# A change to a kernel

A Trainium2 kernel in raw Bass. Each change is traced through the code before it is run; then its result is given, and at the end why.

## The inputs

The reference program's inputs, by name, type and shape:

~~~text
L0_attn_a_x: float32 [4, 512, 256]
L0_attn_a_log_decay: float32 [16]
L0_attn_a_Wq: float32 [256, 256]
L0_attn_a_Wk: float32 [256, 256]
L0_attn_a_Wv: float32 [256, 256]
L0_attn_a_Wo: float32 [256, 256]
L0_attn_a_Wg1: float32 [256, 16]
L0_attn_a_Wg2: float32 [16, 256]
L0_attn_a_norm_w: float32 [256]
L0_attn_b_Wq: float32 [256, 256]
L0_attn_b_Wk: float32 [256, 64]
L0_attn_b_Wv: float32 [256, 64]
L0_attn_b_Wout: float32 [256, 256]
L0_ffn_gate_weight: float32 [32, 256]
L0_ffn_gate_up_proj: float32 [32, 192, 256]
L0_ffn_down_proj: float32 [32, 256, 96]
~~~

## The kernel

This version passes the check below. Parts that the changes do not touch are left out, as marked.

~~~python
from contextlib import ExitStack, contextmanager
import concourse.bass as bass
import numpy as np
from concourse import mybir
F32 = mybir.dt.float32
F32R = mybir.dt.float32r
I32 = mybir.dt.int32
U32 = mybir.dt.uint32
ALU = mybir.AluOpType
ACT = mybir.ActivationFunctionType
AX = mybir.AxisListType
P = 128
B, N, D = 4, 512, 256
TT = N // P
NT = B * TT
KD = D // P
H, HD = 16, 16
KV = 4
# ... lines 19 to 24 stand in the diff
ROOM = NT * P + P
# ... lines 26 to 39 stand in the diff
@contextmanager
def signals(nc):
    given = []
    def sem(name):
        given.append(nc.alloc_semaphore(name))
        return given[-1]
# ... lines 46 to 53 left out
class Placer:
    def __init__(self, area, use):
        self.area, self.use, self.at = area, use, area.start
    def take(self, name, shape, dt):
        size = int(np.prod(shape[1:])) * 4
        v = self.area.nc.alloc_sbuf_tensor_at(f"{self.use}_{name}", shape, dt, offset=self.at)
        self.at += (size + 31) // 32 * 32
        assert self.at <= self.area.end
        return v
def loaded_parts(nc, ctx, name, shape):
    hi = ctx.enter_context(nc.sbuf_tensor(f"{name}_hi", shape, F32R))
    area = Area(nc, ctx, f"{name}_area", int(np.prod(shape[1:])))
# ... lines 66 to 72 left out
    def settle(self):
        self.eng.wait_ge(self.sem, self.base + self.n)
# ... lines 75 to 79 left out
def product(nc, out, stationary, moving, start, stop):
    pairs = [(s, m, sp, mp) for s, m in zip(stationary, moving) for sp, mp in PASSES]
    for i, (s, m, sp, mp) in enumerate(pairs):
        last = nc.tensor.matmul(out, s.hi if sp == "hi" else s.lo, m.hi if mp == "hi" else m.lo,
# ... lines 84 to 86 left out
def lightning(nc, X, ident, ps, d, routing, xs_dram, tables_loaded, first_loads, x_loaded):
# ... lines 88 to 96 left out
    with ExitStack() as ctx:
        signal = ctx.enter_context(signals(nc))
        def sb(n, shape, dt=F32):
            return ctx.enter_context(nc.sbuf_tensor(f"a_{n}", shape, dt))
        def sem(n):
            return signal(f"a_{n}")
        def parts(n, shape):
# ... lines 104 to 116 left out
        left = sb("left", [P, 1])
# ... lines 118 to 179 left out
        def first(b):
            return isinstance(b, int) and b == 0
        def last(b):
# ... lines 183 to 208 left out
        def split_loaded(eng, loads, loaded):
            eng.wait_ge(loaded, 16 * len(loads))
            for w, raw, _ in loads:
                nc.scalar.copy(w.hi[:, :, :], raw[:, :, :]).then_inc(w_hi_done, 1)
# ... lines 213 to 374 left out
        def _(act):
            def project(s, g, h):
# ... lines 377 to 389 left out
                if s == 4:
                    act.wait_ge(g1_ready, g + 1)
                    nc.scalar.copy(g1[:, :], front[:, 0:W]).then_inc(g1_sb, 1)
# ... lines 393 to 404 left out
            def finish(n, q, b):
                c = TT * b + n
                if q == 0 and exists(c - 1):
# ... lines 408 to 410 left out
                    nc.scalar.copy(o_t[:, (n - 1) % 2, :], ps[:, bank_o, :]).then_inc(o_sb, 1)
# ... lines 412 to 440 left out
            for s in range(STEPS_AHEAD):
                project(s, 0, 0)
                if s == 1:
# ... lines 444 to 451 left out
                    nc.scalar.activation(chunk_decay[:, :], ld_rows[:, :], ACT.Exp,
                                         scale=float(P)).then_inc(decay_raw, 1)
# ... lines 454 to 460 left out
        def _(pool):
            def mask(u, b):
# ... lines 463 to 470 left out
                rows = head_rows[:, (q % 2) * 4:(q % 2) * 4 + 4][:, :, None].broadcast_to([P, 4, P])
                nc.gpsimd.tensor_tensor(q_mask[:, q % 2, :, :], src, rows, ALU.mult).then_inc(mask_ready, 1)
            def finish(n, q, b):
# ... lines 474 to 481 left out
                if q == 2 and exists(c - 1):
# ... lines 483 to 485 left out
                    nc.gpsimd.tensor_tensor(sq[:, :], og[:, (n - 1) % 2, :], og[:, (n - 1) % 2, :],
                                            ALU.mult).then_inc(sq_ready, 1)
# ... lines 488 to 515 left out
        def _(dve):
# ... lines 517 to 527 left out
            def decayed(n, b):
# ... lines 529 to 533 left out
                nc.vector.tensor_tensor(k_dec[:, n % 2, :].rearrange("p (h e) -> p h e", e=HD),
                                        k_tok[:, n, :].rearrange("p (h e) -> p h e", e=HD),
                                        k_decay[:, :, None].broadcast_to([P, H, HD]),
                                        ALU.mult).then_inc(dec_ready, 1)
                nc.vector.tensor_tensor(q_dec[:, n % 2, :, :], q_t[:, :, n * P:(n + 1) * P], q_decay[:, :, :],
                                        ALU.mult).then_inc(dec_ready, 1)
            def weigh(u, b):
                q = u % QUADS
                dve.wait_ge(score_ready, UNITS * b + u + 1)
                nc.vector.tensor_tensor(weights[:, q % 2, :, :],
                                        ps[:, bank_s + q % 2, :].rearrange("p (j c) -> p j c", j=4),
                                        decay[:, 4 * q:4 * q + 4, :], ALU.mult).then_inc(weight_ready, 1)
# ... lines 546 to 566 left out
            def finish(n, q, b):
# ... lines 568 to 572 left out
                if q == 2 and exists(c - 3):
                    dve.wait_ge(y_ready, c - 2)
                    x = X[:, bass.ds(c - 3, 1), :]
                    nc.vector.tensor_tensor(x, x, ps[:, bank_y, D:2 * D][:, None, :], ALU.add).then_inc(y_added, 1)
                if q == 1 and exists(c - 1):
# ... lines 578 to 582 left out
                    nc.vector.tensor_tensor(og[:, (n - 1) % 2, :].rearrange("p (h e) -> p h e", e=HD), src,
                                            gate[:, (n - 1) % TT, :].rearrange("p (h e) -> p h e", e=HD),
                                            ALU.mult).then_inc(og_ready, 1)
                if q == 2 and exists(c - 2):
                    rows = og[:, n % 2, :].rearrange("p (h e) -> p h e", e=HD)
                    dve.wait_ge(rrms_ready, 2 * (c - 1))
                    nc.vector.tensor_tensor(rows, rows, rrms[:, :, None].broadcast_to([P, H, HD]),
                                            ALU.mult).then_inc(scaled, 1)
# ... lines 591 to 593 left out
                    nc.vector.tensor_tensor(og_norm[:, :], og[:, n % 2, :], norm_w[:, :], ALU.mult).then_inc(normed, 1)
                if q == 3 and exists(c - 1):
                    dve.wait_ge(sq_ready, c)
                    nc.vector.tensor_reduce(ss[:, :], sq[:, :].rearrange("p (h e) -> p h e", e=HD),
                                            AX.X, ALU.add).then_inc(ss_ready, 1)
# ... lines 599 to 601 left out
                    nc.vector.tensor_scalar(ms[:, :], ss[:, :], 1.0 / HD, 1e-5, ALU.mult, ALU.add).then_inc(ms_ready, 1)
# ... lines 603 to 638 left out
            nc.vector.tensor_scalar(k_left[:, :], ld_heads[:, :], left[:, 0:1], None,
                                    ALU.mult).then_inc(k_left_done, 1)
            dve.wait_ge(decay_raw, 2)
            nc.vector.tensor_tensor(decay[:, :, :], decay[:, :, :], causal[:, None, :].broadcast_to([P, H, P]),
                                    ALU.mult).then_inc(decay_done, 1)
# ... lines 644 to 649 left out
class Norm:
    def __init__(self, nc, take, signal, name, xn, tiles=TT):
        def sb(n, shape):
            return take(f"{name}_{n}", shape, F32)
# ... lines 654 to 656 left out
        self.steps = 2 * tiles + 1
# ... lines 658 to 670 left out
    def statistics(self, eng, steps, f, x):
# ... lines 672 to 679 left out
        nc.vector.tensor_tensor(self.var_eps[:, :], self.mean_var[:, :, 1], self.eps[:, :],
                                ALU.add).then_inc(self.var_ready, 1)
# ... lines 682 to 685 left out
    def scale(self, eng, f, x):
# ... lines 687 to 689 left out
        for t in range(self.tiles):
            self.nc.vector.tensor_scalar(self.xn[:, t, :], x[:, t, :], self.mean_var[:, t, 0:1],
                                         self.rstd[:, t:t + 1], ALU.subtract, ALU.mult).then_inc(self.xn_ready, 1)
# ... lines 693 to 698 left out
    def high(self, eng, f, k, xt, bank):
        eng.wait_ge(self.turned, KD * f + k + 1)
        self.nc.scalar.copy(xt.hi[:, k, :], bank[:, 0:self.tiles * P]).then_inc(self.hi_ready, 1)
# ... lines 702 to 707 left out
class Tables:
    def __init__(self, nc, sb):
# ... lines 710 to 714 left out
        self.shift = sb("shift", [P, 1])
        self.dummy = sb("dummy_row", [P, 1])
        self.first = sb("first", [P, E])
        self.expert = sb("expert", [P, CLASSES * E])
        self.first_row = sb("first_row", [P, E])
        self.carry = sb("carry", [P, E])
        self.whole = sb("whole", [P, NT])
        self.part = sb("part", [P, NT])
        self.slot = sb("slot", [P, TT])
class Routing:
# ... lines 725 to 731 stand in the diff
        def sem(n):
            return signal(f"{name}_{n}")
        self.nc, self.X, self.ident, self.tables = nc, X, ident, tables
        self.rows, self.xt, self.tab, self.pads, self.index = rows, xt, tab, pads, index
        self.stats = sb("stats", [P, TT, 6])
        self.mean_var = sb("mean_var", [P, TT, 2])
# ... lines 738 to 741 left out
        self.shift = sb("shift", [P, TT, E])
        self.ex = sb("ex", [P, TT, E])
        self.den = sb("den", [P, TT])
        self.rden = sb("rden", [P, TT])
        self.prob = sb("prob", [P, TT, E + TOPK])
        self.best = sb("best", [P, TT, TOPK])
        self.total = sb("total", [P, TT])
        self.total_c = sb("total_c", [P, TT])
        self.rtotal = sb("rtotal", [P, TT])
# ... lines 751 to 766 stand in the diff
        self.placed8 = self.cum
        self.count = sb("count", [P, 2, E])
        self.real = sb("real", [P, 2, E])
        self.full = sb("full", [P, E, NT])
        self.nth = self.full[:, 0:TT * E // NT, :].rearrange("p (t a) b -> p t (a b)", t=TT)
        self.covered = sb("covered", [P, CLASSES, E])
# ... lines 773 to 788 left out
        self.const_set, self.root_ready = sem("const_set"), sem("root_ready")
        self.var_ready, self.rstd_ready, self.xn_ready = sem("var_ready"), sem("rstd_ready"), sem("xn_ready")
        self.turned, self.xt_ready = sem("turned"), sem("xt_ready")
        self.logit_ready, self.shifted, self.exp_done = sem("logit_ready"), sem("shifted"), sem("exp_done")
        self.chosen_ready, self.pos_ready, self.index_ready = sem("chosen_ready"), sem("pos_ready"), sem("index_ready")
        self.counted, self.listed = sem("counted"), sem("listed")
# ... lines 795 to 804 stand in the diff
    def exponent(self, pool):
        self.nc.gpsimd.memset(self.root[:, :], -0.5).then_inc(self.root_ready, 1)
        pool.wait_ge(self.root_ready, 1)
    def x_rows(self, f):
        return self.rows[:, f % self.RINGS, :, :]
    def gpsimd(self, pool, step, f):
        if step == 1:
            pool.wait_ge(self.var_ready, f + 1)
# ... lines 813 to 819 stand in the diff
            xs, bass.IndirectOffsetOnAxis(self.index[:, f, t, r:r + 1].bitcast(U32), 0),
            self.x_rows(f)[:, t, :], None, bounds_check=STORED - 1, oob_is_err=True).then_inc(self.scattered[f], 16)
    def tensor(self, pe, step, f, banks):
        nc, ps = self.nc, banks
        if step in (4, 5):
            k = step - 4
# ... lines 826 to 835 left out
        if step == 6:
            pe.wait_ge(self.xt_ready, KD * (f + 1))
            for t in range(TT):
                for k in range(KD):
                    ins = nc.tensor.matmul(ps[2][:, t * E:(t + 1) * E], self.xt[:, k, t * P:(t + 1) * P],
                                           self.tables.w_r[:, k, :], start=(k == 0), stop=(k == KD - 1))
            ins.then_inc(self.logit_ready, 1)
        if step == 11:
            pe.wait_ge(self.chosen_ready, f + 1)
            out = ps[3][:, 0:TT * E]
            nc.tensor.matmul(out, self.tables.upper[:, :], self.chosen[:, :, :], start=True, stop=False)
            nc.tensor.matmul(out, self.tables.ones[:, :], self.before[:, 0:TT, :], start=False, stop=True)
            nc.tensor.matmul(ps[3][:, TT * E:(TT + 1) * E], self.tables.ones[:, :], self.before[:, TT, :],
                             start=True, stop=True)
            nc.tensor.matmul(ps[3][:, (TT + 1) * E:(TT + 2) * E], self.tables.ones[:, :], self.before[:, TT // 2, :],
                             start=True, stop=True).then_inc(self.pos_ready, 1)
    def scalar(self, act, step, f, banks):
        nc = self.nc
        if step in (4, 5):
            k = step - 4
            act.wait_ge(self.turned, KD * f + k + 1)
            nc.scalar.copy(self.xt[:, k, :], banks[k]).then_inc(self.xt_ready, 1)
        if step == 7:
            act.wait_ge(self.shifted, f + 1)
            nc.scalar.activation(self.ex[:, :, :], self.shift[:, :, :], ACT.Exp).then_inc(self.exp_done, 1)
    def vector(self, dve, step, f, banks):
        nc, tables = self.nc, self.tables
        steps = Steps(dve, self.vec)
        steps.n = self.vec_n
        def each(v, n):
            return v[:, :, None].broadcast_to([P, TT, n])
        if step == 0:
# ... lines 868 to 873 left out
            nc.vector.tensor_scalar(self.var_eps[:, :], self.mean_var[:, :, 1], 1e-5, None,
                                    ALU.add).then_inc(self.var_ready, 1)
        if step == 2:
            dve.wait_ge(self.rstd_ready, f + 1)
            if f >= self.RINGS:
                dve.wait_ge(self.scattered[f - self.RINGS], 16 * self.ALL)
            rows = self.x_rows(f)
            for t in range(TT):
                nc.vector.tensor_scalar(rows[:, t, 0:D], self.X[:, f * TT + t, :], self.mean_var[:, t, 0:1],
                                        self.rstd[:, t:t + 1], ALU.subtract, ALU.mult).then_inc(self.xn_ready, 1)
        if step == 6:
# ... lines 885 to 888 left out
            nc.vector.tensor_tensor(self.shift[:, :, :], logit, each(self.top, E),
                                    ALU.subtract).then_inc(self.shifted, 1)
        if step == 7:
            dve.wait_ge(self.const_set, self.CONSTANTS)
            dve.wait_ge(self.exp_done, f + 1)
            steps(nc.vector.tensor_reduce(self.den[:, :], self.ex[:, :, :], AX.X, ALU.add))
            steps.settle()
            steps(nc.vector.reciprocal(self.rden[:, :], self.den[:, :]))
            steps.settle()
            steps(nc.vector.tensor_tensor(self.prob[:, :, 0:E], self.ex[:, :, :], each(self.rden, E), ALU.mult))
            steps.settle()
            for t in range(TT):
                steps(nc.vector.max(self.best[:, t, :], self.prob[:, t, 0:E]))
# ... lines 902 to 914 stand in the diff
                                              ALU.add))
                if t < TT - 1:
                    steps.settle()
            steps.settle()
            nc.vector.tensor_reduce(self.total[:, :], self.best[:, :, :], AX.X,
                                    ALU.add).then_inc(self.chosen_ready, 1)
        if step == 9:
# ... lines 922 to 926 left out
            steps(nc.vector.tensor_tensor(self.renorm[:, :, :], self.best[:, :, :], each(self.rtotal, TOPK),
                                          ALU.mult))
            steps.settle()
            steps(nc.vector.tensor_tensor_scan(self.nth.rearrange("p t e -> p (t e)"),
                                               self.ones8[:, 0:TT * E],
                                               self.chosen[:, :, :].rearrange("p t e -> p (t e)"), 0.0, ALU.mult,
                                               ALU.add))
            for t in range(TT):
# ... lines 935 to 952 stand in the diff
                steps(nc.vector.match_replace(self.rest[:, t, :], self.key[:, t, :], self.prob[:, t, :], 0.0))
            steps.settle()
            steps(nc.vector.reciprocal(self.rmass[:, :], self.mass_c[:, :]))
            steps(nc.vector.tensor_tensor(self.found[:, :, :], self.prob[:, :, 0:E], self.rest[:, :, 0:E],
                                          ALU.subtract))
            steps.settle()
            steps(nc.vector.tensor_tensor(self.x_rows(f)[:, :, D:D + E], self.found[:, :, :], each(self.rmass, E),
                                          ALU.mult))
        if step == 12:
            dve.wait_ge(self.pos_ready, f + 1)
            steps.settle()
            steps(nc.vector.tensor_tensor(self.place[:, :, :], banks[3][:, 0:TT * E].rearrange("p (t e) -> p t e", e=E),
                                          self.chosen[:, :, :], ALU.mult))
            nc.vector.tensor_copy(self.count[:, :, :],
                                  banks[3][:, TT * E:(TT + 2) * E].rearrange("p (c e) -> p c e", e=E)
                                  ).then_inc(self.counted, 1)
            steps.settle()
# ... lines 970 to 976 stand in the diff
            self.count_tiles(dve, f)
        for n, (after, tiles) in enumerate(PHASES):
            if after == f and step in (13, 14):
                self.list_tiles(dve, step, n, tiles)
    def tiles_of(self, steps, dst, count, least):
        nc = self.nc
        steps(nc.vector.tensor_tensor(self.full[:, :, :], count[:, :, None].broadcast_to([P, E, NT]),
                                      least[:, None, :].broadcast_to([P, E, NT]), ALU.is_ge))
        steps.settle()
        steps(nc.vector.tensor_reduce(dst, self.full[:, :, :], AX.X, ALU.add))
        steps.settle()
    def count_tiles(self, dve, f):
        nc, tables = self.nc, self.tables
        steps = Steps(dve, self.lst)
        steps.n = self.lst_n
        dve.wait_ge(self.counted, f + 1)
        steps(nc.vector.tensor_tensor(self.real[:, :, :], self.count[:, :, :],
                                      tables.first_row[:, None, :].broadcast_to([P, 2, E]), ALU.subtract))
        steps.settle()
        if f < B - 1:
            self.tiles_of(steps, self.covered[:, f - 1, :], self.real[:, 0, :], tables.part)
            self.tiles_of(steps, self.whole[:, :], self.real[:, 0, :], tables.whole)
        else:
            self.tiles_of(steps, self.covered[:, f - 1, :], self.real[:, 1, :], tables.part)
            self.tiles_of(steps, self.covered[:, f, :], self.real[:, 0, :], tables.part)
        self.lst_n = steps.n
    def list_tiles(self, dve, step, n, tiles):
        nc, tables = self.nc, self.tables
        steps = Steps(dve, self.lst)
        steps.n = self.lst_n
        final = n == len(PHASES) - 1
        Q = (1, 2, CLASSES)[n]
# ... lines 1009 to 1011 left out
        def each(v, q=Q):
            return v[:, None, :].broadcast_to([P, q, E])
# ... lines 1014 to 1036 left out
        if step == 14:
# ... lines 1038 to 1042 left out
            steps(nc.vector.scalar_tensor_tensor(out=self.ahead[:, 0:Q, :], in0=self.ahead[:, 0:Q, :], scalar=float(P),
                                                 in1=each(tables.first), op0=ALU.mult, op1=ALU.add))
            steps.settle()
            steps(nc.vector.tensor_tensor(flat(self.own_row), flat(self.own), flat(self.ahead), ALU.mult))
            steps(nc.vector.tensor_tensor(flat(self.le), flat(self.own), tables.expert[:, 0:Q * E], ALU.mult))
            steps(nc.vector.tensor_reduce(self.valid[:, :], flat(self.own), AX.X, ALU.add))
            steps.settle()
            steps(nc.vector.tensor_reduce(self.row[:, :], flat(self.own_row), AX.X, ALU.add))
            steps(nc.vector.tensor_reduce(self.eid[:, :], flat(self.le), AX.X, ALU.add))
            steps.settle()
            steps(nc.vector.scalar_tensor_tensor(out=self.row[:, :], in0=self.valid[:, :], scalar=tables.shift[:, 0:1],
                                                 in1=self.row[:, :], op0=ALU.mult, op1=ALU.add))
            if final:
                steps(nc.vector.tensor_scalar(self.pads[:, :], self.count[:, 0, :], -1.0, None, ALU.add))
            else:
                steps(nc.vector.tensor_scalar(flat(self.used), flat(self.since), -1.0, float(tiles), ALU.mult, ALU.add))
# ... lines 1059 to 1061 left out
                for q in range(Q):
                    steps(nc.vector.scalar_tensor_tensor(out=self.done_tiles[:, :], in0=self.used[:, q, :], scalar=0.0,
                                                         in1=self.done_tiles[:, :], op0=ALU.max, op1=ALU.add))
                    steps.settle()
            steps.settle()
            steps(nc.vector.tensor_copy(self.tab[:, n, 0:1], self.eid[:, :]))
            nc.vector.tensor_tensor(self.tab[:, n, 1:2], self.row[:, :], tables.dummy[:, :], ALU.add).then_inc(self.listed, 1)
        self.lst_n = steps.n
    def wait_tiles(self, eng, n):
# ... lines 1071 to 1077 stand in the diff
        self.loaded = [sem(f"loaded{i}") for i in range(self.RING)]
        self.folded, self.added = sem("folded"), sem("added")
    def at(self, u):
        return (u - TILES // 2) % RESULTS
    def wait_free(self, eng, u):
        if u >= RESULTS:
            eng.wait_ge(self.scattered[self.at(u)], 32 * (u // RESULTS))
    def wait_scattered(self, eng, pairs):
        for u in range(max(0, pairs - RESULTS), pairs):
            eng.wait_ge(self.scattered[self.at(u)], 32 * (u // RESULTS + 1))
    def scatter(self, pool, u):
        i = self.at(u)
# ... lines 1090 to 1107 stand in the diff
def experts(nc, ident, ps, name, routing, w_gu, w_d, xs_dram, results, steps_at, scatters_at, results_at, loads_at,
            adds_at, out_rows, wait_weights):
    RING = 8
    PAIRS = TILES // 2
    LAST = len(PHASES) - 1
    GU = 2 * INTER
# ... lines 1114 to 1120 stand in the diff
            return ctx.enter_context(nc.sbuf_tensor(f"{name}_{n}", shape, dt))
        def sem(n):
            return signal(f"{name}_{n}")
        xs = sb("xs", [P, RING, 2, ROW])
        xts = sb("xts", [P, 2, 2 * KD * P])
        gate = sb("gate", [P, 2, 2, INTER])
        h = sb("h", [P, 2, 2, P])
        hts = sb("hts", [P, 2, 2 * P])
        loaded = [sem(f"loaded{i}") for i in range(RING)]
# ... lines 1130 to 1135 left out
        starts = [sum(tiles for _, tiles in PHASES[:n]) for n in range(len(PHASES))]
        assert nc.sbuf_base <= RESULTS_AT
# ... lines 1138 to 1148 left out
        def _(sp):
            def load(i):
                u, j = i // 2, i % 2
                n, at = place(i)
                if at == 0:
                    routing.wait_tiles(sp, n)
                    for f in range(PHASES[n][0] + 1):
                        sp.wait_ge(routing.scattered[f], 16 * routing.ALL)
                    if n == LAST:
                        sp.wait_ge(pads_stored, 16 * E)
                if j == 0 and u >= RING:
                    sp.wait_ge(y_ready, u - RING + 1)
# ... lines 1161 to 1163 left out
                sp.dma_start(xs[:, u % RING, j, :], xs_dram[bass.ds(row, P), :]).then_inc(loaded[u % RING], 16)
            def store_pads(first, count):
                if first == 0:
                    routing.wait_tiles(sp, LAST)
                for e in range(first, first + count):
# ... lines 1169 to 1171 left out
                    sp.dma_start(xs_dram[bass.ds(row, P), :],
                                 routing.tables.pad_rows[:, :]).then_inc(pads_stored, 16)
            def load_results(t):
                if t % TT == 0:
                    results.wait_scattered(sp, LOADED[t // TT])
# ... lines 1177 to 1191 left out
            if out_rows is not None:
                for t in range(NT - results.RING, NT):
                    store(t)
                sp.wait_ge(out_stored, 16 * NT)
        @block.tensor
        def _(pe):
            def turn(u):
                pe.wait_ge(loaded[u % RING], 32 * (u // RING + 1))
# ... lines 1200 to 1249 left out
        def _(act):
            def keep_x(u):
# ... lines 1252 to 1254 left out
                nc.scalar.copy(xts[:, u % 2, :], ps[:, bank_x[u % 2], :]).then_inc(xt_sb, 1)
# ... lines 1256 to 1261 left out
            def keep_hidden(u):
# ... lines 1263 to 1265 left out
                nc.scalar.copy(hts[:, u % 2, :], ps[:, bank_h, 0:2 * P]).then_inc(ht_sb, 1)
# ... lines 1267 to 1276 left out
        def _(dve):
            def gated(u):
# ... lines 1279 to 1284 left out
                nc.vector.tensor_tensor(h[:, u % 2, :, 0:INTER], up, gate[:, u % 2, :, :],
                                        ALU.mult).then_inc(h_ready, 1)
            def weigh(u):
                experts_of = [expert_of(dve, mybir.EngineType.DVE, 2 * u + j) for j in range(2)]
                dve.wait_ge(loaded[u % RING], 32 * (u // RING + 1))
# ... lines 1290 to 1310 left out
        def _(pool):
# ... lines 1312 to 1319 left out
            if out_rows is None:
                results.wait_scattered(pool, PAIRS - LATER)
def attention(nc, X, ident, ps, d, area, routing, xs_dram, results, load_down):
    PAIRS = H // 2
# ... lines 1324 to 1326 left out
    ROT = D + KV * HD
    HEADS = H + KV
    LAG = 2
    RING = LAG + 1
    LATE = 6
    with ExitStack() as ctx:
        signal = ctx.enter_context(signals(nc))
        def sb(n, shape, dt=F32):
            return ctx.enter_context(nc.sbuf_tensor(f"b_{n}", shape, dt))
# ... lines 1336 to 1396 left out
        def first(b):
            return isinstance(b, int) and b == 0
        def last(b):
            return isinstance(b, int) and b == B - 1
        def x_of(f):
            return X[:, bass.ds(f * TT, TT), :]
        def turn_bank(f, i):
            return 0 if first(f) and i < LATE and i % 2 == 1 else 4
        def heads_bank(y, b):
            return ps[:, y if last(b) else bank_out, :]
        def project_bank(y, b):
            return ps[:, 2 + y if last(b) else bank_out, :]
        def steps_at(slot, b):
            table = ROUTE_LAST if last(b) else ROUTE
# ... lines 1411 to 1414 left out
        def slots_of(spans, slot):
            at = 0
            for begin, end, each in spans:
                if begin <= slot < end:
                    return range(at + (slot - begin) * each, at + (slot - begin + 1) * each)
                at += (end - begin) * each
# ... lines 1421 to 1430 stand in the diff
        def results_at(slot, b):
            if b < 0:
                for i in slots_of(((2, 5, 1), (17, 21, 2)), slot):
                    yield LATE_PAIRS[i]
        def adds_at(slot, b):
# ... lines 1436 to 1438 left out
        def batches(body):
            for b in range(B):
                body(b, b < B - 1)
        @block.sync
        def _(sp):
# ... lines 1444 to 1446 left out
            for t in range(TT, NT):
                if t == 3 * TT:
                    results.wait_scattered(sp, TILES // 2)
                results.load(sp, t)
            sp.wait_ge(q_turned, PAIRS * B)
            sp.wait_ge(k_turned, PAIRS * B)
            sp.wait_ge(v_copied, KV * B)
            load_down(sp)
        @block.tensor
        def _(pe):
            def prepare(slot, f):
                if slot == 6:
                    if not first(f):
                        pe.wait_ge(q_parts, PAIRS * f)
                        pe.wait_ge(k_parts, PAIRS * f)
# ... lines 1462 to 1474 left out
            def turn(f, i):
# ... lines 1476 to 1481 left out
                elif turn_bank(f, i) == turn_bank(f, i - 1):
                    pe.wait_ge(q_parts, PAIRS * f + i)
                    pe.wait_ge(k_parts, PAIRS * f + i)
# ... lines 1485 to 1487 left out
                for t in range(TT):
                    rows = q_stack[:, t * H + 2 * i:t * H + 2 * i + 2, :].rearrange("p r c -> p (r c)")
# ... lines 1490 to 1496 left out
            def logits(u, b):
                g, st, jp = u // GROUP, u // 2 % TT, u % 2
                if u % GROUP == 0:
                    pe.wait_ge(q_parts, PAIRS * b + 2 * g + 2)
                    pe.wait_ge(k_parts, PAIRS * b + 2 * g + 2)
# ... lines 1502 to 1534 left out
            def turn_heads(y, b):
                if y == 0:
                    pe.wait_ge(head_ready, KV * (b + 1))
                if last(b):
                    pe.wait_ge(exp_done, UNITS * B)
# ... lines 1540 to 1566 left out
            def body(b, more):
                for u in range(UNITS):
# ... lines 1569 to 1581 left out
                    for step, f in steps_at(u, b):
                        if step == 4:
                            pe.wait_ge(qkv_sb, TT * min(b + 2, B))
                            pe.wait_ge(q_parts, PAIRS * (b + 1))
                            pe.wait_ge(k_parts, PAIRS * (b + 1))
# ... lines 1587 to 1597 left out
        def _(act):
            def prepare(slot, f):
# ... lines 1600 to 1602 left out
                if 10 <= slot < 10 + TT:
# ... lines 1604 to 1607 left out
                    nc.scalar.copy(raw[:, t, :], ps[:, 4 + t % 2, 0:QKV]).then_inc(qkv_sb, 1)
                if slot == 20:
                    act.wait_ge(rotated, f + 1)
                    nc.scalar.copy(q_rows[:, :, :, 0:HD].bitcast(F32R), by_head(raw_q)).then_inc(q_hi, 1)
                if slot == 21:
                    nc.scalar.copy(q_rows[:, :, :, HD:2 * HD].bitcast(F32R), by_head(raw_q)).then_inc(q_hi, 1)
# ... lines 1614 to 1619 left out
            def q_out(f, i):
                act.wait_ge(q_turned, PAIRS * f + i + 1)
                nc.scalar.copy(q_t[:, i, :], ps[:, turn_bank(f, i), :]).then_inc(q_parts, 1)
# ... lines 1623 to 1630 left out
            def body(b, more):
                for u in range(UNITS):
# ... lines 1633 to 1639 left out
                    if u == 0 and first(b):
                        results.wait_scattered(act, TILES // 2)
                    if u >= RING:
                        act.wait_ge(values_done, UNITS * b + u - RING + 1)
# ... lines 1644 to 1646 left out
                    nc.scalar.activation(probs[:, u % RING, :, :], ps[:, 2 * (u % 2):2 * (u % 2) + 2, :], ACT.Exp,
                                         scale=float(HD) ** -0.5).then_inc(exp_done, 1)
# ... lines 1649 to 1651 left out
            nc.scalar.copy(w_qkv.hi[:, :], w_qkv_raw[:, :]).then_inc(w_hi_done, 1)
# ... lines 1653 to 1657 left out
            nc.scalar.copy(w_out.hi[:, :, :], w_out_raw[:, :, :]).then_inc(w_hi_done, 1)
# ... lines 1659 to 1662 left out
        def _(pool):
            def prepare(slot, f):
                if slot == 1 and not first(f):
                    norm.invert(pool, f)
                if 11 <= slot < 11 + TT:
                    t = slot - 11
                    pool.wait_ge(qkv_sb, TT * f + t + 1)
                    nc.gpsimd.tensor_tensor(squares[:, t, :], raw[:, t, 0:ROT], raw[:, t, 0:ROT],
                                            ALU.mult).then_inc(squares_done, 1)
# ... lines 1672 to 1700 left out
        def _(dve):
            half = HD // 2
            def rotate(t, f, steps):
                def table(v, o, n):
                    return v[:, t, None, o:o + n].broadcast_to([P, HEADS, n])
                rows, cos_term, sin_term = (v[:, t, 0:ROT].rearrange("p (h e) -> p h e", e=HD)
# ... lines 1707 to 1718 left out
            def prepare(slot, f, done):
# ... lines 1720 to 1724 left out
                if slot == 5:
                    if not first(f):
                        dve.wait_ge(q_turned, PAIRS * f)
# ... lines 1728 to 1739 left out
                if slot == 15:
                    steps.settle()
                    nc.vector.tensor_scalar(mean_sq[:, 0, :], ssq[:, 0, :], 1.0 / D, 1e-6, ALU.mult, ALU.add)
                    nc.vector.tensor_scalar(mean_sq[:, 1, :], ssq[:, 1, :], 1.0 / (KV * HD), 1e-6, ALU.mult,
                                            ALU.add).then_inc(mean_ready, 1)
                if slot == 17:
                    dve.wait_ge(rrms_ready, f + 1)
                    nc.vector.tensor_tensor(raw_q, raw_q, rrms[:, 0, :, None].broadcast_to([P, TT, D]), ALU.mult)
                    nc.vector.tensor_tensor(raw_k, raw_k, rrms[:, 1, :, None].broadcast_to([P, TT, KV * HD]),
                                            ALU.mult).then_inc(rotated, 1)
# ... lines 1750 to 1772 left out
            def k_out(f, i):
                dve.wait_ge(k_turned, PAIRS * f + i + 1)
# ... lines 1775 to 1780 left out
            def normalise(g, b):
# ... lines 1782 to 1787 left out
                nc.vector.tensor_tensor(by_head(heads[:, :, :])[:, :, g * G:(g + 1) * G, :], values[:, :, :, 0:HD],
                                        rsum[:, :, :, None].broadcast_to([P, TT, G, HD]),
                                        ALU.mult).then_inc(head_ready, 1)
            def add_out(y, b):
                dve.wait_ge(y_ready, 2 * b + y + 1)
                x = X[:, bass.ds(b * TT + 2 * y, 2), :]
                nc.vector.tensor_tensor(x, x, project_bank(y, b).rearrange("p (t n) -> p t n", t=2),
                                        ALU.add).then_inc(y_added, 1)
# ... lines 1796 to 1833 left out
            for slot in range(UNITS):
                for t in adds_at(slot, -1):
                    results.add(dve, t)
# ... lines 1837 to 1847 left out
            for slot in range(FINISH):
                finish(slot, B - 1)
def program(nc, d, out):
    x_rows = d["x"].rearrange("b (t p) n -> p (b t) n", p=P)
    out_rows = out.rearrange("b (t p) n -> p (b t) n", p=P)
    with ExitStack() as ctx:
        signal = ctx.enter_context(signals(nc))
        def sb(n, shape, dt=F32):
            return ctx.enter_context(nc.sbuf_tensor(n, shape, dt))
        X = sb("X", [P, NT, D])
        ident = sb("ident", [P, P])
        ps = ctx.enter_context(nc.psum_tensor("ps", [P, 8, N], F32))
        w_gu = sb("w_gu", [P, KD, WIDE])
        area = Area(nc, ctx, "area", AREA)
        w_d = {use: Placer(area, use).take("w_d", [P, E * D], F32) for use in ("f", "g")}
        tables = Tables(nc, sb)
        rows = sb("route_rows", [P, Routing.RINGS, TT, ROW])
# ... lines 1865 to 1876 stand in the diff
        down_loaded = {use: signal(f"down_loaded_{use}") for use in ("f", "g")}
        loads = [(tables.upper[:, :], d["upper"]), (tables.w_r[:, :, :].rearrange("p k n -> p (k n)"), d["Wr"]),
                 (tables.iota[:, :], d["iota"]), (tables.first_row[:, :], d["first_row"]),
                 (tables.carry[:, :], d["carry"]), (tables.whole[:, :], d["whole"]), (tables.part[:, :], d["part"]),
                 (tables.shift[:, :], d["shift"]), (tables.dummy[:, :], d["dummy"]), (tables.first[:, :], d["first"]),
                 (tables.expert[:, :], d["expert"]), (tables.ones[:, :], d["all_ones"]), (tables.slot[:, :], d["slot"])]
# ... lines 1883 to 1885 left out
        def first_loads(sp, part):
# ... lines 1887 to 1889 left out
            sp.dma_start(X[:, TT:NT, :], x_rows[:, TT:NT, :]).then_inc(x_loaded[1], 16)
            for dst, src in loads:
                sp.dma_start(dst, src).then_inc(tables_loaded, 16)
            sp.dma_start(tables.pad_rows[:, :], d["pad_rows"]).then_inc(pad_loaded, 16)
# ... lines 1894 to 1896 left out
            sp.dma_start(xs_dram[DUMMY:STORED, :].rearrange("(b p) n -> p b n", p=P),
                         tables.pad_rows[:, None, :].broadcast_to([P, E, ROW])).then_inc(dummy_stored, 16)
        def steps_at(u):
            if u < Routing.STEPS:
                yield u, B - 1
        def scatters_at(u, scattered):
            left = (Routing.ALL - scattered) // 2
            if u < left:
                yield B - 2, scattered + 2 * u
                yield B - 2, scattered + 2 * u + 1
            at = 2 * (u - Routing.PLACED)
            if left <= u and 0 <= at < Routing.ALL:
                yield B - 1, at
                yield B - 1, at + 1
        def results_at(u, scattered, last):
            busy = Routing.PLACED + Routing.ALL // 2
            pairs = TILES // 2 if last else TILES // 2 - LATER
            left = (Routing.ALL - scattered) // 2
            early = 6 if last else 4
            if u == Routing.PLACED - 1:
                for v in range(early):
                    yield v
            if u == busy:
# ... lines 1920 to 1926 stand in the diff
        def weights_ready(use):
            def wait(eng):
                eng.wait_ge(gu_loaded, 16)
                eng.wait_ge(down_loaded[use], 16)
                eng.wait_ge(dummy_stored, 16)
            return wait
        for use in ("f", "g"):
            with signals(nc) as of_routing, ExitStack() as held:
                def take(n, shape, dt=F32):
                    return held.enter_context(nc.sbuf_tensor(n, shape, dt))
                routing = Routing(nc, take, of_routing, f"{use}_route", X, ident, tables, rows, route_xt, tab, pads,
                                  index)
                results = Results(nc, lambda n: signal(f"{use}_result_{n}"), X, ys, slots, parts, y_dram)
                if use == "f":
                    lightning(nc, X, ident, ps, d, routing, xs_dram, tables_loaded, first_loads, x_loaded)
                    scattered = 8
                else:
                    attention(nc, X, ident, ps, d, area, routing, xs_dram, held_results, lambda sp: load_down(sp, "g"))
                    scattered = 18
                final = use == "g"
                experts(nc, ident, ps, use, routing, w_gu, w_d[use], xs_dram, results, steps_at,
                        lambda u: scatters_at(u, scattered), lambda u: results_at(u, scattered, final),
# ... lines 1949 to 1951 left out
def halves(w):
    return np.ascontiguousarray(w.reshape(KD, P, -1).transpose(1, 0, 2).reshape(P, -1))
def columns(w, n):
    out = np.zeros((w.shape[0], n), w.dtype)
    out[:, :w.shape[1]] = w
    return out
def constants():
    f = np.float32
    c = {"ident": np.eye(P, dtype=f)}
    i = np.arange(P)
    c["gap"] = np.maximum(i[None, :] - i[:, None], 0).astype(f)
    c["causal"] = (i[None, :] >= i[:, None]).astype(f)
    c["ahead"] = np.broadcast_to((i + 1).astype(f), (P, P)).copy()
    c["left"] = (P - 1 - i).astype(f)[:, None].copy()
    c["upper"] = (i[:, None] < i[None, :]).astype(f)
    c["all_ones"] = np.ones((P, P), f)
    c["iota"] = i.astype(f)[:, None].copy()
    c["first_row"] = np.broadcast_to((np.arange(E) * ROOM + 1).astype(f), (P, E)).copy()
    c["carry"] = c["first_row"] * (i == 0).astype(f)[:, None]
# ... lines 1971 to 1984 stand in the diff
    angle = np.arange(N, dtype=f)[:, None] * (f(1.0) / scale)[None, :]
    sin, cos = np.sin(angle), np.cos(angle)
    for name, v in (("sin", np.concatenate([-sin, sin], 1)), ("cos", np.concatenate([cos, cos], 1))):
        c[name] = v.reshape(TT, P, HD).transpose(1, 0, 2).reshape(P, -1).astype(f)
    return {k: np.ascontiguousarray(v) for k, v in c.items()}
def layout(v):
    a = {"x": v["L0_attn_a_x"]}
    p = "L0_attn_a_"
    a["Wqkv"] = halves(np.concatenate([v[p + "Wq"], v[p + "Wk"], v[p + "Wv"]], 1))
# ... lines 1994 to 1996 left out
    a["norm_w"] = np.broadcast_to(v[p + "norm_w"], (P, D))
    a["ld_heads"] = np.broadcast_to(v[p + "log_decay"], (P, H))
    a["ld_rows"] = np.repeat(v[p + "log_decay"], HD).reshape(KD, P).T
    p = "L0_attn_b_"
    a["WqkvB"] = halves(np.concatenate([v[p + "Wq"], v[p + "Wk"], v[p + "Wv"]], 1))
# ... lines 2002 to 2006 left out
    return {k: np.ascontiguousarray(x) for k, x in a.items()}
def kernel(**inputs):
# ... lines 2009 to 2011 left out
    arrays = {**layout({k: np.asarray(v) for k, v in inputs.items()}), **constants()}
    d = {k: nc.dram_tensor(f"in_{k}", a.shape, mybir.dt.from_np(a.dtype), kind="ExternalInput").ap()
         for k, a in arrays.items()}
    out = nc.dram_tensor("out_0", (B, N, D), F32, kind="ExternalOutput").ap()
# ... lines 2016 to 2018 left out
~~~

## The check

Each version is built for the chip and then run in the instruction-level simulator with its race detector on. The run must end, and the outputs must be finite and agree with the reference within bounds. A version can fail by a data race, a semaphore race, a deadlock, NaN or inf, wrong values, a read of memory that it has not written, or a refusal by the build. The simulator fills memory that was never written with NaN and refuses most reads of bytes that still belong to an earlier tile. The race detector takes semaphore waits and drains, with what follows from them, as order. Queue order serves between TensorE's matmuls and transposes, except in the row-tile case below; on another engine it does not order a compute instruction's write after an earlier compute instruction's read, whatever the distance. It also counts as data races, when nothing orders them, two engines on one PSUM bank and 32-partition quadrant, reads included; two matmuls from different row tiles of one tiling mode into one bank and quadrant; and two Pool instructions in which different Q7 cores both read or both write the same 16 partitions, the cores being counted from each operand's start partition. A wait on an engine's compute instruction covers its earlier compute instructions. Most reads of SBUF or PSUM bytes last written under another tensor's name are refused, padding included.

## Change 1, to the kernel above

~~~diff
--- before.py
+++ after.py
@@ -19,6 +19,8 @@
 G = H // KV
 PAD = 32
 E, TOPK, KEEP = 32, 8, 0.8
+RANKS = TOPK - 1
+assert (TOPK - 1) / TOPK > KEEP
 INTER = 96
 QKV = D + 2 * KV * HD
 ROW = D + 2 * E
@@ -26,14 +28,14 @@
 DUMMY = E * ROOM
 NOWHERE = 1 << 20
 CLASSES = 4
-COVERED = 96
+COVERED = 2 * TT * RANKS + E
 STORED = DUMMY + E * P
 PARTS_AT = 212960
 RESULTS = 22
 LATER = 11
 RESULTS_AT = PARTS_AT - RESULTS * 2 * D * 4
-TILES = NT * P * TOPK // P + E
-PHASES = ((1, 32), (2, 32), (3, TILES - 64))
+TILES = NT * RANKS + E
+PHASES = ((1, 24), (2, 28), (3, TILES - 52))
 WIDE = E * 2 * INTER
 AREA = 4 * TT * H * HD + TT * QKV + 3 * 4 * TT * KV * HD
 PASSES = (("hi", "hi"), ("hi", "lo"), ("lo", "hi"))
@@ -725,7 +727,7 @@
     STEPS = 15
     PLACED = 13
     RINGS = 2
-    ALL = TT * TOPK
+    ALL = TT * RANKS
     def __init__(self, nc, take, signal, name, X, ident, tables, rows, xt, tab, pads, index):
         def sb(n, shape, dt=F32):
             return take(f"{name}_{n}", shape, dt)
@@ -751,16 +753,15 @@
         self.renorm = sb("renorm", [P, TT, TOPK])
         self.ones8 = sb("ones8", [P, CLASSES * E])
         self.cum = sb("cum", [P, TT, TOPK])
-        self.active = sb("active", [P, TT, TOPK])
-        self.kept = sb("kept", [P, TT, TOPK])
-        self.inactive = sb("inactive", [P, TT, TOPK])
+        self.active = sb("active", [P, TT, RANKS])
+        self.kept = sb("kept", [P, TT, RANKS])
+        self.inactive = sb("inactive", [P, TT, RANKS])
         self.key = sb("key", [P, TT, TOPK])
         self.mass = sb("mass", [P, TT])
         self.mass_c = sb("mass_c", [P, TT])
         self.rmass = sb("rmass", [P, TT])
         self.rest = sb("rest", [P, TT, E + TOPK])
         self.found = sb("found", [P, TT, E])
-        self.others = self.shift
         self.chosen = sb("chosen", [P, TT, E])
         self.before = sb("before", [P, TT + 1, E])
         self.place = self.found
@@ -795,10 +796,11 @@
         self.scattered = [sem(f"scattered{f}") for f in range(B)]
         self.vec_n = 0
         self.lst_n = 0
-    CONSTANTS = 4
+    CONSTANTS = 5
     def set_constants(self):
         nc = self.nc
         nc.vector.memset(self.prob[:, :, E:], -1.0).then_inc(self.const_set, 1)
+        nc.vector.memset(self.key[:, :, RANKS:], -1.0).then_inc(self.const_set, 1)
         nc.vector.memset(self.active[:, :, 0:1], 1.0).then_inc(self.const_set, 1)
         nc.vector.memset(self.ones8[:, :], 1.0).then_inc(self.const_set, 1)
         nc.vector.memset(self.done_tiles[:, :], 0.0).then_inc(self.const_set, 1)
@@ -813,7 +815,7 @@
             self.nc.gpsimd.tensor_tensor(self.rstd[:, :], self.var_eps[:, :], self.root[:, :],
                                          ALU.pow).then_inc(self.rstd_ready, 1)
     def scatter(self, pool, f, k, xs):
-        t, r = k // TOPK, k % TOPK
+        t, r = k // RANKS, k % RANKS
         if k == 0:
             pool.wait_ge(self.index_ready, f + 1)
         self.nc.gpsimd.indirect_dma_start(
@@ -902,13 +904,16 @@
             steps.settle()
         if step == 8:
             for t in range(TT):
-                steps(nc.vector.match_replace(self.others[:, t, :], self.best[:, t, :], self.prob[:, t, 0:E], -1.0))
+                steps(nc.vector.tensor_copy(self.key[:, t, 0:RANKS], self.best[:, t, 0:RANKS]))
+            steps.settle()
+            for t in range(TT):
+                steps(nc.vector.match_replace(self.rest[:, t, :], self.key[:, t, :], self.prob[:, t, :], -2.0))
             if f >= 1:
                 dve.wait_ge(self.pos_ready, f)
             src = tables.carry[:, :] if f == 0 else self.before[:, TT, :]
             steps(nc.vector.tensor_copy(self.before[:, 0, :], src))
             steps.settle()
-            steps(nc.vector.tensor_scalar(self.chosen[:, :, :], self.others[:, :, :], 0.0, None, ALU.is_lt))
+            steps(nc.vector.tensor_scalar(self.chosen[:, :, :], self.rest[:, :, 0:E], 0.0, None, ALU.is_lt))
             steps.settle()
             for t in range(TT):
                 steps(nc.vector.tensor_tensor(self.before[:, t + 1, :], self.before[:, t, :], self.chosen[:, t, :],
@@ -935,18 +940,18 @@
                 steps(nc.vector.tensor_tensor_scan(self.cum[:, t, :], self.ones8[:, 0:TOPK], self.renorm[:, t, :],
                                                    0.0, ALU.mult, ALU.add))
             steps.settle()
-            steps(nc.vector.tensor_scalar(self.active[:, :, 1:TOPK], self.cum[:, :, 0:TOPK - 1], KEEP, None,
+            steps(nc.vector.tensor_scalar(self.active[:, :, 1:RANKS], self.cum[:, :, 0:RANKS - 1], KEEP, None,
                                           ALU.is_lt))
             steps.settle()
         if step == 10:
             steps(nc.vector.scalar_tensor_tensor(out=self.x_rows(f)[:, :, D + E:ROW], in0=self.nth,
-                                                 scalar=float(f * TT * P * TOPK), in1=each(tables.slot, E),
+                                                 scalar=float(f * TT * P * RANKS), in1=each(tables.slot, E),
                                                  op0=ALU.add, op1=ALU.add))
-            steps(nc.vector.tensor_tensor(self.kept[:, :, :], self.best[:, :, :], self.active[:, :, :], ALU.mult))
+            steps(nc.vector.tensor_tensor(self.kept[:, :, :], self.best[:, :, 0:RANKS], self.active[:, :, :], ALU.mult))
             steps(nc.vector.tensor_scalar(self.inactive[:, :, :], self.active[:, :, :], -1.0, None, ALU.add))
             steps.settle()
             steps(nc.vector.tensor_reduce(self.mass[:, :], self.kept[:, :, :], AX.X, ALU.add))
-            steps(nc.vector.tensor_tensor(self.key[:, :, :], self.kept[:, :, :], self.inactive[:, :, :], ALU.add))
+            steps(nc.vector.tensor_tensor(self.key[:, :, 0:RANKS], self.kept[:, :, :], self.inactive[:, :, :], ALU.add))
             steps.settle()
             steps(nc.vector.tensor_scalar(self.mass_c[:, :], self.mass[:, :], 1e-12, None, ALU.max))
             for t in range(TT):
@@ -970,7 +975,7 @@
             for t in range(TT):
                 steps(nc.vector.max(self.placed8[:, t, :], self.place[:, t, :]))
             steps.settle()
-            nc.vector.tensor_scalar(self.index[:, f, :, :], self.placed8[:, :, :], -1.0, None,
+            nc.vector.tensor_scalar(self.index[:, f, :, :], self.placed8[:, :, 0:RANKS], -1.0, None,
                                     ALU.add).then_inc(self.index_ready, 1)
         self.vec_n = steps.n
         if f >= 1 and step == 13:
@@ -1071,7 +1076,7 @@
         eng.wait_ge(self.listed, n + 1)
 class Results:
     RING = 2
-    FOLDS = TOPK.bit_length() - 1
+    FOLDS = RANKS.bit_length()
     def __init__(self, nc, sem, X, ys, slots, parts, y_dram):
         self.nc, self.X, self.ys, self.slots, self.parts, self.y_dram = nc, X, ys, slots, parts, y_dram
         self.scattered = [sem(f"scattered{i}") for i in range(RESULTS)]
@@ -1090,18 +1095,18 @@
         for j in range(2):
             self.nc.gpsimd.indirect_dma_start(
                 self.y_dram, bass.IndirectOffsetOnAxis(self.slots[:, i, j:j + 1].bitcast(U32), 0), self.ys[:, i, j, :],
-                None, bounds_check=NT * P * TOPK - 1, oob_is_err=False).then_inc(self.scattered[i], 16)
+                None, bounds_check=NT * P * RANKS - 1, oob_is_err=False).then_inc(self.scattered[i], 16)
     def load(self, sp, t):
         if t >= self.RING:
             sp.wait_ge(self.added, t - self.RING + 1)
-        rows = self.y_dram[t * P * TOPK:(t + 1) * P * TOPK, :].rearrange("(p r) n -> p r n", r=TOPK)
+        rows = self.y_dram[t * P * RANKS:(t + 1) * P * RANKS, :].rearrange("(p r) n -> p r n", r=RANKS)
         sp.dma_start(self.parts[:, t % self.RING, :, :], rows).then_inc(self.loaded[t % self.RING], 16)
     def add(self, dve, t):
         dve.wait_ge(self.loaded[t % self.RING], 16 * (t // self.RING + 1))
-        parts, left = self.parts[:, t % self.RING, :, :], TOPK
+        parts, left = self.parts[:, t % self.RING, :, :], RANKS
         for fold in range(self.FOLDS):
-            left //= 2
-            self.nc.vector.tensor_tensor(parts[:, 0:left, :], parts[:, 0:left, :], parts[:, left:2 * left, :],
+            pairs, left = left // 2, (left + 1) // 2
+            self.nc.vector.tensor_tensor(parts[:, 0:pairs, :], parts[:, 0:pairs, :], parts[:, left:left + pairs, :],
                                          ALU.add).then_inc(self.folded, 1)
             dve.wait_ge(self.folded, self.FOLDS * t + fold + 1)
         self.nc.vector.tensor_tensor(self.X[:, t, :], self.X[:, t, :], parts[:, 0, :], ALU.add).then_inc(self.added, 1)
@@ -1114,7 +1119,7 @@
     FLUSH = 4
     PADS_AT = 20
     PADS = 4
-    LOADED = (COVERED // 2, COVERED // 2, COVERED // 2 + 16, PAIRS)
+    LOADED = (COVERED // 2, COVERED // 2, (COVERED + TT * RANKS) // 2, PAIRS)
     with ExitStack() as ctx:
         signal = ctx.enter_context(signals(nc))
         def sb(n, shape, dt=F32):
@@ -1421,10 +1426,10 @@
             return range(0)
         def scatters_at(slot, b):
             if b == B - 2:
-                for k in slots_of(((2, 10, 1), (17, 29, 2)), slot):
+                for k in slots_of(((2, 10, 1), (17, 27, 2)), slot):
                     yield 0, k
             if last(b):
-                for k in slots_of(((0, 10, 1), (12, 23, 2)), slot):
+                for k in slots_of(((0, 10, 1), (12, 21, 2)), slot):
                     yield 1, k
                 for k in slots_of(((23, UNITS, 2),), slot):
                     yield 2, k
@@ -1865,12 +1870,12 @@
         route_xt = sb("route_xt", [P, KD, N])
         tab = sb("tab", [P, len(PHASES), 2], I32)
         pads = sb("pads", [P, E], I32)
-        index = sb("index", [P, B, TT, TOPK], I32)
+        index = sb("index", [P, B, TT, RANKS], I32)
         xs_dram = nc.dram_tensor("expert_rows", (STORED, ROW), F32, kind="Internal").ap()
-        y_dram = nc.dram_tensor("result_rows", (NT * P * TOPK, D), F32, kind="Internal").ap()
+        y_dram = nc.dram_tensor("result_rows", (NT * P * RANKS, D), F32, kind="Internal").ap()
         slots = sb("result_slots", [P, RESULTS, 2], I32)
         ys = nc.alloc_sbuf_tensor_at("ys", [P, RESULTS, 2, D], F32, offset=RESULTS_AT)
-        parts = nc.alloc_sbuf_tensor_at("parts", [P, Results.RING, TOPK, D], F32, offset=PARTS_AT)
+        parts = nc.alloc_sbuf_tensor_at("parts", [P, Results.RING, RANKS, D], F32, offset=PARTS_AT)
         x_loaded = [signal(f"x_loaded{i}") for i in range(2)]
         tables_loaded, pad_loaded = signal("tables_loaded"), signal("pad_loaded")
         gu_loaded, dummy_stored = signal("gu_loaded"), signal("dummy_stored")
@@ -1920,7 +1925,7 @@
                 for v in range(early, pairs):
                     yield v
         def sums_at(u, last):
-            first, count = (70, NT) if last else (74, TT)
+            first, count = (62, NT) if last else (66, TT)
             at = u - first
             if at >= 0 and at % 2 == 0 and at // 2 < count:
                 yield at // 2
@@ -1971,14 +1976,14 @@
     j = np.arange(NT)
     c["whole"] = np.broadcast_to((P * (j + 1)).astype(f), (P, NT)).copy()
     c["part"] = np.broadcast_to((P * j + 1).astype(f), (P, NT)).copy()
-    c["dummy"] = (DUMMY + P * np.maximum(i - 2 * E, 0)).astype(f)[:, None].copy()
+    c["dummy"] = (DUMMY + P * np.maximum(i - (TILES - 52 - E), 0)).astype(f)[:, None].copy()
     c["shift"] = (P * i).astype(f)[:, None] - c["dummy"]
     c["first"] = c["first_row"] - f(1)
     c["expert"] = np.broadcast_to(np.tile(np.arange(E), CLASSES).astype(f), (P, CLASSES * E)).copy()
     c["pad_rows"] = np.zeros((P, ROW), f)
     c["pad_rows"][:, D + E:] = NOWHERE
     t = np.arange(TT)
-    c["slot"] = (TOPK * (t[None, :] * P + i[:, None]) - TOPK * t[None, :] - 1).astype(f)
+    c["slot"] = (RANKS * (t[None, :] * P + i[:, None]) - RANKS * t[None, :] - 1).astype(f)
     c["head_rows"] = (i[:, None] // HD == np.arange(P // HD)[None, :]).astype(f)
     c["diagonal"] = np.repeat(c["head_rows"], PAD, axis=1)
     scale = f(10000.0) ** (np.arange(0, HD, 2, dtype=f) / f(HD))
~~~

### Trace

1. Hunks in order.
- Constants: `RANKS` = 7, an assert, `COVERED` 96 to 88, `TILES` 160 to 144, `PHASES` tiles (32, 32, 96) to (24, 28, 92).
- `Routing.ALL` 32 to 28; `active`, `kept`, `inactive` 7 wide; `others` removed.
- `CONSTANTS` 4 to 5, new memset of `key[:, :, 7:]`.
- `scatter`: t, r by 7.
- Step 8: `key` copied from `best`, `match_replace` into `rest`, `chosen` from `rest`.
- Steps 9 and 10: ranges of 7, slot base times 7.
- Step 12: `index` from `placed8[:, :, 0:7]`.
- `Results`: `FOLDS`, bounds, rows of 7, uneven fold.
- `LOADED` (48, 48, 64, 80) to (44, 44, 58, 72).
- Attention `scatters_at` ranges; `index`, `y_dram`, `parts` shapes.
- `sums_at` starts 62 and 66; `dummy` and `slot` tables.

2. Is dropping the eighth rank exact? `best` is sorted and `renorm` sums to 1, so the first seven hold at least 7/8. The old `active[7]` was `cum[6] < 0.8`, which is never true. The eighth weight was already zero and `mass` is unchanged. The assert 0.875 > 0.8 holds.

3. Step 8, values. `key` holds seven best values and -1. `prob[:, :, E:]` holds eight -1 entries, so the -1 key hits a pad column outside `rest[:, :, 0:E]`. Exactly seven entries become -2, and `ALU.is_lt` against 0.0 picks seven. At step 10 at most six of the seven are inactive (`active[..., 0]` = 1), so at most seven -1 keys meet eight pads. Values hold.

4. Step 8, order on the Vector engine. The constant column of `key` is covered by `dve.wait_ge(self.const_set, self.CONSTANTS)` in step 7; the memsets are `prob`, `key`, `active`, `ones8`, `done_tiles`: five. `best` is settled before `tensor_copy`; `steps.settle()` follows the copies; another settle stands between `match_replace` and `chosen`. In step 10 the old `rest` is read by `found`, and a settle follows before the next batch. `key` is rewritten in step 10 only after several settles. No open pair remains.

5. Slots. `nth` counts chosen across t, so it gives 7t + rank; `slot` subtracts 7t + 1 and adds 7·token; the base is f·512·7. The result is 7·token + rank - 1, each row of `y_dram` once. `placed8` sorts seven positive places first, so `0:RANKS` takes exactly these. `index` and `scatter` agree at k = 0 (0,0), 13 (1,6), 27 (3,6).

6. Fold. `left` = 7: `pairs` = 3, `left` = 4, rows 0..2 += 4..6. Then 2 and 2, then 1 and 1. `FOLDS` = `(7).bit_length()` = 3, matching the waits on `folded`. `parts` shrinks from 16384 to 14336 bytes.

7. Phase sizes. Two batches give 56 tiles of rows; whole tiles number at least 56 - 31.75, so 25 or more, above 24. Three batches: 84 - 31.75, so at least 53, above 52. In all, at most 112 + 32 = 144. `dummy` starts at 144 - 52 - 32 = 60, so indices 60..91 map to 0..31. `LOADED`: 88 / 2 = 44 and 116 / 2 = 58. All consistent.

8. Scatter counts. Attention: 8 + 20 = 28 for batch 0 and 10 + 18 = 28 for batch 1. In `program`, `left` = (28 - 8) / 2 = 10 or (28 - 18) / 2 = 5; the last pieces are 26, 27. For B - 1, u = 13..26 gives 0..27. `busy` = 27 comes after. Lightning's own scatter loop is left out.

9. Result slots. `at(0)` = -72 mod 22 = 16; pairs 61..71 take slots 11..21, as the former last eleven did. `wait_free` asks 32·(u // 22), the number of earlier uses. Pool scatters pairs 0..3 or 0..5 at u = 12; the rest at 27, in use `f` without the last eleven (`LATER`). Without those later ones the writers reach pair 25 or 27 before needing a slot, and the routing scatters between do not need more pairs. No cycle here.

10. The last phase now begins at tile 52, pair 26; before it began at tile 64, pair 32. Its first load executes `routing.wait_tiles(sp, n)`, waits on all `scattered[f]`, and `sp.wait_ge(pads_stored, 16 * E)`, that is 512. Who raises `pads_stored`? Only `store_pads`, whose DMAs are issued on the same SP queue. The wait therefore needs all 32 pad stores to stand earlier in the SP program than the load of pair 26.

11. `PADS_AT = 20` and `PADS = 4` are untouched, with `store_pads(first, count)`. Taken as four pads per slot, 32 / 4 = 8 slots are needed: 20 to 27. Slot 20 gives `pads_stored` 64, slot 25 gives 384, slot 26 gives 448, slot 27 gives 512. The passing version loads pair 32 after slot 27 if SP loads pair u at slot u. The new version loads pair 26 at slot 26 at the latest: at most 28 stores have been issued, 448 < 512, and the remaining four stores stand behind the wait. A lookahead only makes this earlier.

12. Could another engine release it? No: the count is raised by SP's own DMAs, and a semaphore wait on the issuing sequencer precedes later dispatch, as the Trainium skill's DMA page says. The SP loop itself, lines 1177 to 1191, is left out. If `PADS` were the number of slots (eight pads each, 20 to 23), pair 26 would be safe. The parameter `count` and the name favour four per call, but the printed lines do not fix it.

13. Remaining places. `scattered[3]` for pair 26 needs Pool steps to 26, which depend on DVE step 12 and on pairs 0..5 only, so that wait closes. `listed` for the last phase comes from DVE slot 14, below pair 26. `sums_at` moves by eight, equal to the pair reduction of 80 - 72, and 44 or 58 scattered pairs do not require later loads.

14. Weighing. Routing arithmetic, order, shapes and fold all close. The one place found that does not close is the pad schedule, where an unaltered constant meets a moved one: stores spread over slots 20 to 27 against a last phase that moved from pair 32 to pair 26, with waiter and producer on one queue. The likely outcome is that SP stops at pair 26 waiting for pads it has not yet issued, and the run hangs. The doubt is the unprinted loop; if it finishes the pads by slot 25, nothing else found would fail.

Verdict before the run: it deadlocks (chance of passing: 43 in 100).

### Result

The version deadlocked.

~~~text
DeadlockException: Deadlock detected!
simulate(): machine quiescent with 5 timeline(s) still parked — deadlock:
  Core 0: SP waits for an instruction of its own.
  Core 0: SP is stuck at I-4236 (EventSemaphore, just before kernel.py:1166): f_pads_stored (Sem173) is 384 and must be >= 512. SP I-4260 (DMACopy, kernel.py:1177) would add 16, but comes 9 instructions after this wait, on the same engine; 7 more instructions would add to it.
  Core 0: PE is stuck at I-6656 (EventSemaphore, just before kernel.py:1210): f_loaded2 (Sem157) is 96 and must be >= 128. SP I-4244 (DMACopy, kernel.py:1169) would add 16, but comes 3 instructions after I-4236, where SP is stuck; 11 more instructions would add to it.
  Core 0: ACT is stuck at I-9828 (EventSemaphore, just before kernel.py:1260): f_turned (Sem163) is 26 and must be >= 27. PE I-6660 (Matmult, kernel.py:1210) would add 1, but comes 4 instructions after I-6656, where PE is stuck; 45 more instructions would add to it.
  Core 0: DVE is stuck at I-11303 (EventSemaphore, just before kernel.py:1290): f_silu_done (Sem166) is 25 and must be >= 26. ACT I-9832 (Activation, kernel.py:1266) would add 1, but comes 3 instructions after I-9828, where ACT is stuck; 46 more instructions would add to it.
  Core 0: PL is stuck at I-13601 (RegisterMove, just before kernel.py:1096): f_y_ready (Sem172) is 23 and must be >= 24. DVE I-11335 (TensorScalarPtr, kernel.py:1302) would add 1, but comes 12 instructions after I-11303, where DVE is stuck; 48 more instructions would add to it.
~~~

## Trying a fix

Steps 10 and 11 found this fault. SP holds `f_pads_stored` at 384 of 512: 24 of 32 pad stores precede the wait. SP's own I-4260 stands 9 instructions behind it. `PADS_AT` must move two slots earlier, likely putting all eight calls before pair 26.

~~~diff
--- before.py
+++ after.py
@@ -1118,5 +1118,5 @@
     GU = 2 * INTER
     FLUSH = 4
-    PADS_AT = 20
+    PADS_AT = 18
     PADS = 4
     LOADED = (COVERED // 2, COVERED // 2, (COVERED + TT * RANKS) // 2, PAIRS)
~~~

Four stores per slot from 18 to 25 should raise `pads_stored` to 512 before the load of pair 26. The new risk is the earlier `routing.wait_tiles(sp, LAST)` at slot 18: DVE must finish step 14 with only the pairs loaded by then, which slot 14 likely allows. No count or space changes. Faults behind the hang, in the late sums or in the second layer, remain possible; the trace found none. Chance of passing: 80 in 100.

The patched version passed the check.

The run confirms that all 32 pad stores now precede the load that waits for them, and that no further fault shows in the simulator; the patched version was not run on a chip. The patch cures the fault. It gives up only two slots of delay before `store_pads` waits for the last list. That eight calls precede pair 26, and that DVE is done by slot 18, were guesses at the left-out SP and DVE loops. Moving the last phase later in `PHASES` would not serve: with 24 stores before pair 26 and, as it seems, four more per pair, it would have to start at pair 28, tile 56, while three batches are sure of only 53 whole tiles.

## Why change 1 failed

A wait can be met only by increments whose instructions do not stand behind it on the same queue. `sp.wait_ge(pads_stored, 16 * E)` counts SP's own DMAs, so all the stores of `store_pads` must be issued before the last phase's first load.

Before the change the last phase began at pair 32, six pairs later, after all 32 stores; that distance protected the lines, and nothing ties `PADS_AT` to `PHASES`.

A chip would hang too (not run): the Trainium skill's DMA page says a semaphore wait happens on the issuing sequencer before dispatch.

The trace in hindsight. The forecast was right. Steps 10 and 11 decided it. Step 11 is loose in one place: "the remaining four stores stand behind the wait". Eight stood there, since 384 is 24 stores; its own "slot 25 gives 384" was the actual value, and its 28 was only an upper bound. The result speaks against the doubt in step 12: eight stores per slot from 20 to 23 would likely have finished before pair 26, and the patched version's pass with a start two slots earlier fits four per slot. Step 13's closing of the `scattered` waits is borne out for use `f` by the first run, because SP had passed them, and for use `g` by the pass of the patched version. Steps 11 and 12 rested on the left-out SP loop, and step 9's "the rest at 27", which `results_at` prints, on the left-out Pool loop that calls it.

To carry over. When a change moves the start of a phase whose first load waits for stores issued on the same queue, recount how many of those stores precede the load, including schedule constants that the change leaves alone.
